# A change to a kernel

A Trainium2 kernel in Tile. Each change is traced through the code before it is run; then its result is given, and at the end why.

## The inputs

From the reference program:

~~~python
kernel_name = 'mk_cond_resid_d2_seqx_1024_8a9c8b'
def setup_inputs(seed: int = 0):
    np.random.seed(seed)
    _w = jnp.asarray
    def _rec_inputs():
        import jax
        import jax.numpy as jnp
        _rk = jax.random.key(seed)
        x = -0.000125 + 0.9999 * jax.random.normal(jax.random.fold_in(_rk, 1), (64, 256, 1024), jnp.float32)
        _lenS = 256 - jax.random.randint(jax.random.fold_in(_rk, 7), (64,), 0, max(1, 256 // 4) + 1, jnp.int32)
        _lenS2 = 256 - jax.random.randint(jax.random.fold_in(_rk, 8), (64,), 0, max(1, 256 // 4) + 1, jnp.int32)
        cond_1024 = (-0.00493535 + 1.00056 * jax.random.normal(jax.random.fold_in(_rk, 11), (64, 1024), jnp.float32))
        return x, cond_1024
    x, cond_1024 = _rec_inputs()
    def _L0_cond_setup():
        import jax, jax.numpy as jnp
        import numpy as np
        N, T, D, H = (64, 512, 1024, 1024)
        key = jax.random.key(seed)
        k1, k2, k3, k4 = jax.random.split(key, 4)
        x = jax.random.normal(k1, (N, T, D), dtype=jnp.float32)
        h0 = jax.random.normal(k2, (N, H), dtype=jnp.float32)
        Wx = jax.random.normal(k3, (D, H), dtype=jnp.float32) / np.sqrt(D)
        Wh = jax.random.normal(k4, (H, H), dtype=jnp.float32) / np.sqrt(H)
        b = jnp.zeros((H,), dtype=jnp.float32)
        return {'x': x, 'h0': h0, 'Wx': Wx, 'Wh': Wh, 'b': b}
    _L0_cond_all = _L0_cond_setup()
    _L0_cond_in = {k: v for k, v in _L0_cond_all.items() if k in ('Wx', 'Wh', 'b', )}
    del _L0_cond_all
    def _L1_cond_setup():
        import jax, jax.numpy as jnp
        import numpy as np
        INV_SQRT2 = 0.7071067811865476
        key = jax.random.key(seed)
        k1, k2, k3, k4 = jax.random.split(key, 4)
        B, N, d = (8, 4096, 1024)
        scale = 1.0 / np.sqrt(d)
        return {'v': jax.random.normal(k1, (B, N, d), dtype=jnp.float32), 'q_pool': jax.random.normal(k2, (B, d), dtype=jnp.float32), 'W1': jax.random.normal(k3, (d, d), dtype=jnp.float32) * scale, 'b1': jnp.zeros((d,), dtype=jnp.float32), 'W2': jax.random.normal(k4, (d, d), dtype=jnp.float32) * scale, 'b2': jnp.zeros((d,), dtype=jnp.float32)}
    _L1_cond_all = _L1_cond_setup()
    _L1_cond_in = {k: v for k, v in _L1_cond_all.items() if k in ('W1', 'b1', 'W2', 'b2', )}
    del _L1_cond_all
    return {
        "x": x,
        "cond_1024": cond_1024,
        "L0_cond_Wx": _L0_cond_in["Wx"],
        "L0_cond_Wh": _L0_cond_in["Wh"],
        "L0_cond_b": _L0_cond_in["b"],
        "L1_cond_W1": _L1_cond_in["W1"],
        "L1_cond_b1": _L1_cond_in["b1"],
        "L1_cond_W2": _L1_cond_in["W2"],
        "L1_cond_b2": _L1_cond_in["b2"],
    }
~~~

## The kernel

This version passes the check below.

~~~python
from contextlib import ExitStack
import numpy as np
import concourse.bacc as bacc
import concourse.bass as bass
import concourse.tile as tile
from concourse import mybir
from concourse._compat import with_exitstack
from concourse.bass_utils import run_bass_kernel_spmd
F32 = mybir.dt.float32
F32R = mybir.dt.float32r
I32 = mybir.dt.int32
BF16 = mybir.dt.bfloat16
AF = mybir.ActivationFunctionType
ALU = mybir.AluOpType
N, T, D = 64, 256, 1024
P = 128
R = 32
Q = P // R
B = D // P
G = N // R
F = D // Q
W = G * F
E = F // 2
KB = B // 2
S = 2
M = 3
NP = T // S
HALF = 512
HIGH = -(1 << 12)
UP = float(1 << 12)
DOWN = 1.0 / UP
WARM = 6
LATE = 3
AHEAD = 2
ALONE = LATE + B + 1
RINGS = 1024
@with_exitstack
def tile_cond_resid(
    ctx: ExitStack,
    tc: tile.TileContext,
    xT: bass.AP,
    xN: bass.AP,
    condT: bass.AP,
    wx: bass.AP,
    wh: bass.AP,
    w1T: bass.AP,
    w2T: bass.AP,
    b: bass.AP,
    b1: bass.AP,
    b2: bass.AP,
    yT: bass.AP,
):
    nc = tc.nc
    const = ctx.enter_context(tc.tile_pool(name="const", bufs=1))
    wpool = ctx.enter_context(tc.tile_pool(name="weights", bufs=B))
    slabs = ctx.enter_context(tc.tile_pool(name="slabs", bufs=AHEAD + 4))
    split = ctx.enter_context(tc.tile_pool(name="split", bufs=1))
    xwpool = ctx.enter_context(tc.tile_pool(name="xw", bufs=3))
    work = ctx.enter_context(tc.tile_pool(name="work", bufs=2))
    sums = ctx.enter_context(tc.tile_pool(name="sums", bufs=1))
    dram = ctx.enter_context(tc.tile_pool(name="dram", bufs=2, space=bass.MemoryType.DRAM))
    one_pool = ctx.enter_context(tc.tile_pool(name="acc1", bufs=1, space=bass.MemoryType.PSUM))
    pairs = {}
    def slab(name: str):
        return slabs.tile([P, D], F32, tag="slab", name=name)
    def load_x(i: int):
        pairs[i] = slab(f"x{i}")
        return nc.sync.dma_start(out=pairs[i], in_=xT[i])
    def high_bits(v, name: str):
        t = split.tile([P, D], I32, tag="high", name=name)
        nc.vector.tensor_scalar(out=t, in0=v.bitcast(I32), scalar1=HIGH, scalar2=None, op0=ALU.bitwise_and)
        return t[:].bitcast(F32)
    def sums_tile(name: str):
        return wpool.tile([P, D], F32, tag="t", bufs=3 * KB // 2, name=name)
    def load_weight(k: int):
        raw = sums_tile(f"wx{k}") if k < 3 * KB // 2 else slab(f"wx{k}")
        (nc.sync if k else nc.scalar).dma_start(out=raw, in_=wx[k])
        return raw
    def split_weight(raw, k: int) -> list:
        w0 = high_bits(raw[:], f"wx_high{k}")
        three = [wpool.tile([P, D], F32R, tag=f"wx{i}", name=f"wx{i}_{k}") for i in range(3)]
        nc.scalar.copy(three[0], w0)
        nc.vector.tensor_sub(three[1], raw, w0)
        w1 = three[1][:].bitcast(F32)
        nc.vector.scalar_tensor_tensor(out=three[2], in0=w1, scalar=-UP, in1=w0, op0=ALU.mult, op1=ALU.add)
        nc.scalar.activation(three[1], w1, AF.Copy, scale=UP)
        return three
    def load_bias(v: bass.AP, pool, tag: str, name: str):
        t = pool.tile([P, G, F], F32, tag=tag, name=name)
        for q in range(Q):
            for g in range(G):
                nc.sync.dma_start(out=t[q * R : (q + 1) * R, g, :], in_=v[q : q + 1, :].broadcast_to((R, F)))
        return t[:].rearrange("p g f -> p (g f)")
    def halves(w):
        v = w[:].rearrange("p (q c e) -> p c q e", q=Q, c=2)
        return v[:, 0], v[:, 1]
    class StrassenWeight:
        def __init__(self, raw: list):
            b11, b12, b21, b22 = ([halves(v)[c] for v in raw[r * KB : (r + 1) * KB]] for r in range(2) for c in range(2))
            self.b12 = b12
            self.sides = {1: b11, 2: b21, 3: b22, 7: b12}
        def new(self, i: int, a: list, b: list) -> None:
            out = self.sides[i] = []
            for k in range(KB):
                if k % 2 == 0:
                    two = sums_tile(f"t{i}_{k}")[:].rearrange("p (k q e) -> p k q e", k=2, q=Q)
                out.append(two[:, k % 2])
                nc.vector.tensor_sub(out[k], a[k], b[k])
        def first(self) -> None:
            self.new(5, self.b12, self.sides[1])
        def second(self) -> None:
            self.new(6, self.sides[3], self.sides[5])
        def third(self) -> None:
            b = self.sides
            for k in range(KB):
                nc.vector.tensor_sub(self.b12[k], b[3][k], self.b12[k])
        def fourth(self) -> None:
            self.new(4, self.sides[2], self.sides[6])
    def strassen_product(out, a, i: int, first: bool = False) -> None:
        for k in range(KB):
            for q in range(Q):
                nc.tensor.matmul(
                    out=out[q * R : (q + 1) * R],
                    lhsT=a[:, k * R : (k + 1) * R],
                    rhs=wh_s.sides[i][k][:, q],
                    start=first and k == 0,
                    stop=k == KB - 1,
                    skip_group_check=True,
                    tile_position=(0, q * R),
                )
    def plain_product(ps, vT, w, k: int, of=None, start: bool = True, stop: bool = True) -> None:
        for g in range(G):
            col = of(g) if of else (g * B + k) * R
            for q in range(Q):
                nc.tensor.matmul(
                    out=ps[q * R : (q + 1) * R, g * F : (g + 1) * F],
                    lhsT=vT[:, col : col + R],
                    rhs=w[:, q * F : (q + 1) * F],
                    start=start and k == 0 and g == 0,
                    stop=stop and k == B - 1,
                    skip_group_check=True,
                    tile_position=(0, q * R),
                )
    def strassen_sides(hT, t: int):
        a11, a12, a21, a22 = (hT[:, i * E : (i + 1) * E] for i in range(4))
        s = sums.tile([P, 4, E], F32, tag="s", name=f"s{t}")
        nc.vector.tensor_add(s[:, 0], a21, a22)
        nc.vector.tensor_sub(s[:, 2], a11, a21)
        nc.vector.tensor_sub(s[:, 1], s[:, 0], a11)
        nc.vector.tensor_sub(s[:, 3], a12, s[:, 1])
        return {1: a11, 2: a12, 3: s[:, 3], 4: a22, 5: s[:, 0], 6: s[:, 1], 7: s[:, 2]}
    def flat(v):
        return v[:].rearrange("p i e -> p (i e)")
    def put(xw, t: int):
        acc = bank("acc", f"acc{t}")
        nc.scalar.copy(acc, flat(xw))
        return acc
    def h_product(acc, a: dict, t: int):
        m16, m57 = (bank(f"m{i}", f"m{i}_{t}") for i in (16, 57))
        m16, m5, m7 = m16[:, :E], m57[:, :E], m57[:, E : 2 * E]
        part = [acc[:, i * E : (i + 1) * E] for i in range(3)]
        y = sums.tile([P, 4, E], F32, tag="y", name=f"y{t}")
        u = sums.tile([P, E], F32, tag="u", name=f"u{t}")
        strassen_product(m16, a[1], 1, True)
        nc.scalar.copy(y[:, 0], m16)
        strassen_product(part[0], a[2], 2) if t != S else None
        strassen_product(m5, a[5], 5, True)
        strassen_product(m16, a[6], 6)
        nc.scalar.copy(u, m16)
        strassen_product(m7, a[7], 7)
        strassen_product(part[0], a[2], 2) if t == S else None
        if t == 1:
            for k in range(B - 2, B):
                gate_block(k)
        nc.vector.tensor_add(
            y[:, 1:3], m57[:, : 2 * E].rearrange("p (i e) -> p i e", i=2), u[:].unsqueeze(1).broadcast_to((P, 2, E))
        )
        nc.vector.tensor_add(y[:, 3], m7, y[:, 1])
        strassen_product(part[2], a[4], 4)
        strassen_product(part[1], a[3], 3)
        h = work.tile([P, W], F32, tag="h", bufs=1, name=f"h{t}")
        nc.vector.tensor_add(h, acc, flat(y))
        return h
    def bank(tag: str, name: str):
        return one_pool.tile([P, HALF], F32, tag=tag, name=name)
    def x_matmul(acc, v, which: int, h: int, k: int, start=False, stop=False) -> None:
        nc.tensor.matmul(
            out=acc[h],
            lhsT=v[:, k * P : (k + 1) * P],
            rhs=wx_s[k][which][:, h * HALF : (h + 1) * HALF],
            start=start and k == 0,
            stop=stop and k == B - 1,
        )
    class XWork:
        def __init__(self, i: int):
            self.i, x = i, pairs[i]
            self.high = high_bits(x[:], f"x_high{i}")
        def split(self) -> None:
            self.low()
            self.difference()
        def low(self) -> None:
            i, x = self.i, pairs[self.i]
            self.x1 = split.tile([P, D], F32R, tag="x1", name=f"x1_{i}")
            nc.vector.tensor_sub(self.x1, x, self.high)
        def difference(self) -> None:
            i = self.i
            self.x2 = split.tile([P, D], F32R, tag="x2", name=f"x2_{i}")
            nc.vector.scalar_tensor_tensor(
                out=self.x2, in0=self.high, scalar=1.0 + DOWN, in1=pairs[i], op0=ALU.mult, op1=ALU.subtract
            )
        def cast(self) -> None:
            self.x0 = split.tile([P, D], F32R, tag="x0", name=f"x0_{self.i}")
            nc.scalar.copy(self.x0, self.high)
        def begin(self) -> None:
            self.mixed = [bank(f"mixed{h}", f"mixed{h}_{self.i}") for h in range(2)]
            self.main = [bank(f"main{h}", f"main{h}_{self.i}") for h in range(2)]
        def take_mixed(self) -> None:
            self.sum = split.tile([P, D], F32, tag="sum", name=f"sum_{self.i}")
            for h in range(2):
                s = self.sum[:, h * HALF : (h + 1) * HALF]
                nc.scalar.activation(s, self.mixed[h], AF.Copy, scale=-1.0)
                nc.gpsimd.tensor_add(s, s, b_row[:, h * HALF : (h + 1) * HALF])
        def block(self, k: int) -> None:
            for h in range(2):
                x_matmul(self.main, self.x0, 0, h, k, start=True)
            for h in range(2):
                x_matmul(self.mixed, self.x2, 2, h, k, True, True)
            for h in range(2):
                x_matmul(self.main, self.x1, 1, h, k, stop=True)
        def whole(self) -> None:
            self.begin()
            for h in range(2):
                for k in range(B):
                    x_matmul(self.mixed, self.x2, 2, h, k, True, True)
            for h in range(2):
                for k in range(B):
                    x_matmul(self.main, self.x1, 1, h, k, start=True)
            for h in range(2):
                for k in range(B):
                    x_matmul(self.main, self.x0, 0, h, k, stop=True)
        def first(self) -> None:
            self.cast()
            self.begin()
            def low() -> None:
                for k in range(B):
                    x_matmul(self.main, self.x1, 1, 0, k, start=True)
            low() if self.i == 2 else None
            for h in range(2):
                for k in range(B):
                    x_matmul(self.mixed, self.x2, 2, h, k, True, True)
            self.take_mixed()
            low() if self.i > 2 else None
        def second(self) -> None:
            for k in range(B):
                x_matmul(self.main, self.x1, 1, 1, k, start=True)
            for h in range(2):
                for k in range(B):
                    x_matmul(self.main, self.x0, 0, h, k, stop=True)
        def finish(self) -> list:
            for h in range(2):
                self.finish_half(h)
            return self.relay()
        def finish_half(self, h: int) -> None:
            v = self.sum[:, h * HALF : (h + 1) * HALF]
            nc.vector.scalar_tensor_tensor(
                out=v, in0=self.main[h], scalar=1.0 + DOWN, in1=v, op0=ALU.mult, op1=ALU.add
            )
        def relay(self) -> list:
            return self.reload(self.store()[0])
        def store(self):
            d = dram.tile([P, D], F32, tag="sum_d", name=f"sum_d{self.i}")
            return d, nc.sync.dma_start(out=d, in_=self.sum)
        def reload(self, d, late: bool = False) -> list:
            d = d[:].rearrange("(s g m) (q f) -> s q m g f", s=S, g=G, q=Q)
            xw = []
            for s in range(S):
                name = f"xw{self.i * S + s}"
                if late and (self.i * S + s) % 4 == 3:
                    t = const.tile([P, 4, E], F32, tag="h0T", name=name)
                else:
                    t = xwpool.tile([P, 4, E], F32, tag="xw", name=name)
                for q in range(Q):
                    nc.sync.dma_start(
                        out=t[q * R : (q + 1) * R].rearrange("m (g c) e -> m g (c e)", g=G), in_=d[s, q]
                    )
                xw.append(t)
            return xw
    h0T = const.tile([P, W], F32, tag="h0T", name="h0T")
    b_row = const.tile([P, D], F32, tag="b_row", name="b_row")
    wx_raw = [load_weight(0)]
    pairs[0] = slab("x0")
    for part in (slice(0, 2 * P), slice(2 * P, D)):
        nc.sync.dma_start(out=pairs[0][:, part], in_=xT[0][:, part])
        if part.start == 0:
            wx_raw.append(load_weight(1))
    load_x(1)
    wx_raw += [load_weight(k) for k in range(2, B)]
    nc.sync.dma_start(out=h0T, in_=condT)
    wx_s, wh_raw = [], []
    for k in range(B):
        wh_raw.append(wpool.tile([P, D], F32, tag="wh", name=f"wh_{k}"))
        nc.sync.dma_start(out=wh_raw[k], in_=wh[k])
    b_n = load_bias(b.rearrange("o (q f) -> (o q) f", q=Q), xwpool, "xw", "b_n")
    nc.sync.dma_start(out=b_row, in_=b.broadcast_to((P, D)))
    load_x(2)
    ctx.enter_context(tc.manual_schedule(engines={mybir.EngineType.PE}))
    in_order = ExitStack()
    in_order.enter_context(tc.manual_schedule(engines={mybir.EngineType.DVE, mybir.EngineType.Activation}))
    idle = const.tile([P, W], BF16, tag="spare", name="idle")
    nc.vector.memset(idle, 0.0)
    for _ in range(WARM):
        nc.tensor.matmul(out=bank("m16", "unused"), lhsT=idle[:, :P], rhs=idle, start=True, stop=True)
    acc, acc1, gate_ps = bank("acc", "acc0"), bank("m57", "acc1_raw"), bank("gate", "gate_ps1")
    def x_block(k: int) -> None:
        for s, ps in enumerate((acc, acc1)):
            plain_product(ps, pairs[0], wx_raw[k], k, lambda g: (k * S + s) * N + g * R, stop=s == 1)
    def h_block(k: int) -> None:
        plain_product(acc, h0T, wh_raw[k], k, start=False)
    w1 = []
    def load_w1(k: int) -> None:
        w1.append(sums_tile(f"w1_{k}") if k < 3 * KB // 2 else slab(f"w1_{k}"))
        nc.sync.dma_start(out=w1[k], in_=w1T[k])
    def split_block(k: int) -> None:
        wx_s.append(split_weight(wx_raw[k], k))
    def gate_block(k: int) -> None:
        plain_product(gate_ps, h0T, w1[k], k)
    for k in range(B):
        x_block(k)
        split_block(k)
        if k == 0:
            now = XWork(1)
            now.split()
            now.cast()
            now.begin()
        if k in (3, 5):
            now.block(k // 4)
    for k in range(B):
        load_w1(k)
    for k in range(B):
        h_block(k)
    b1_n = load_bias(b1, const, "spare", "b1_n")
    def gate_hidden(z):
        tc.keep_in_program_order(nc.vector.tensor_add(z, gate_ps, z))
        s = work.tile([P, W], F32, tag="h", bufs=1, name="s1")
        nc.scalar.activation(s, z, AF.Sigmoid)
        nc.vector.tensor_mul(s, s, z)
        g1T = const.tile([P, W], F32, tag="factor", name="g1T")
        nc.vector.transpose(g1T, s)
        return g1T
    def gate_factor(z):
        nc.vector.tensor_add(z, gate_ps, z)
        nc.scalar.activation(z, z, AF.Sigmoid)
        factor = const.tile([P, W], F32, tag="factor", name="factor")
        nc.vector.transpose(factor, z)
        nc.vector.tensor_scalar_add(factor, factor, 2.0)
        return factor
    def blocks(v):
        return v[:].rearrange("p (g b m) -> p g b m", g=G, b=B)
    def x_step(t: int):
        x = pairs[t // S][:].rearrange("p (b s g m) -> p s g b m", b=B, s=S, g=G)
        return x[:, t % S]
    def of_step(x, s: int):
        return x[:].rearrange("p (b s g m) -> p s g b m", b=B, s=S, g=G)[:, s]
    def scale(x, s: int) -> None:
        nc.gpsimd.tensor_mul(of_step(x, s), of_step(x, s), blocks(factor))
    h = work.tile([P, W], F32, tag="h", bufs=1, name="h0")
    nc.vector.tensor_add(h, acc, b_n)
    kept, again, factor = [], [], None
    for t in range(ALONE):
        i, s = divmod(t, S)
        if s == 0 and t:
            xw = xw_next
        if t:
            h = h_product(acc, sides, t)
        hT = work.tile([P, W], F32, tag="hT", name=f"hT{t}")
        nc.scalar.activation(h, h, AF.Tanh)
        nc.vector.transpose(hT, h)
        sides = strassen_sides(hT, t)
        if t == 0:
            acc = bank("acc", "acc1")
            nc.vector.tensor_add(acc, acc1, b_n)
            for k in range(2, B):
                if k == B - 1:
                    for j in range(4):
                        gate_block(j)
                now.block(k)
            now.take_mixed()
            for k in range(4, B - 2):
                gate_block(k)
            later = XWork(2)
            wh_s = StrassenWeight(wh_raw)
            wh_s.first()
            wh_s.second()
            wh_s.third()
            wh_s.fourth()
            xw_next = now.finish()
            later.split()
        elif s == 0:
            acc = put(xw[1], t + 1)
            now.second()
            later = XWork(i + 2)
            later.split()
            xw_next = now.finish()
        if s == 1 and t + 1 < ALONE:
            now = later
            now.first()
            acc = put(xw_next[0], t + 1)
        if t == 1:
            in_order.close()
        if t == 2:
            g1T = gate_hidden(b1_n)
            b2_n = load_bias(b2, const, "h0T", "b2_n")
        x = pairs[i]
        if t == 0:
            hT0 = hT
        elif t == 1:
            for r, v in enumerate((hT0, hT)):
                tc.keep_in_program_order(nc.gpsimd.tensor_add(of_step(x, r), of_step(x, r), blocks(v)))
        elif t + 1 < ALONE:
            nc.gpsimd.tensor_add(of_step(x, s), of_step(x, s), blocks(hT))
        if LATE <= t < LATE + B:
            k = t - LATE
            if k == 0:
                gate_ps = bank("gate", "gate_ps2")
            w2 = slab(f"w2_{k}")
            nc.sync.dma_start(out=w2, in_=w2T[k])
            plain_product(gate_ps, g1T, w2, k)
            if k == B - 1:
                factor = gate_factor(b2_n)
        if t + 1 == ALONE:
            break
        if factor is not None:
            scale(x, s)
        elif s == S - 1:
            kept.append(dram.tile([P, D], F32, tag="kept", bufs=(LATE + B) // S, name=f"kept{i}"))
            nc.sync.dma_start(out=kept[i], in_=x)
        if s == S - 1:
            del pairs[i]
        if s == S - 1 or t + 2 == ALONE:
            load_x(i + 3)
    ctx.enter_context(
        tc.manual_schedule(
            engines={
                mybir.EngineType.DVE,
                mybir.EngineType.Activation,
                mybir.EngineType.Pool,
                mybir.EngineType.SP,
            }
        )
    )
    xws = {ALONE // S: xw_next}
    def quad(v, j: int):
        return v[:, j * E : (j + 1) * E]
    def put_part(t: int, j: int):
        part = bank(("acc", "m57", "gate")[j], f"acc{t}_{j}")[:, :E]
        nc.scalar.copy(part, xws[t // S][t % S][:, j])
        return part
    def residual(t: int, hT) -> None:
        v = x_step(t)
        nc.vector.tensor_add(v, v, blocks(hT))
    def not_ahead_of(dma, ins) -> None:
        tc.add_manual_dep(
            dma.ins,
            ins.ins.name,
            mybir.DependencyInfo(mybir.DependencyClass.Sync, mybir.DependencyReason.DATA),
            reason="transfers stay out of the products of h",
        )
    def store_y(i: int) -> None:
        nc.sync.dma_start(out=yT[i], in_=pairs.pop(i))
    groups = [M] * ((T - ALONE) // M - 1) + [(T - ALONE) % M + M]
    done = [ALONE // S - 1]
    loaded = [i + 3]
    def load_next() -> None:
        k = loaded[0] + 1
        if k > done[0] + 5:
            return
        if k < NP:
            load_x(k)
        elif k == NP:
            ends.append(slab("ends"))
            nc.sync.dma_start(out=ends[0][:, :W], in_=xN)
        loaded[0] = k
    def store_done(t: int) -> None:
        while (done[0] + 1) * S <= t + 1:
            store_y(done[0])
            done[0] += 1
    def beside_x(t: int, later, coming, scaled: list, end: int, mark):
        if later:
            d, dma = later.store()
            not_ahead_of(dma, mark)
        fresh = loaded[0] < NP
        load_next()
        if later:
            xws[later.i] = later.reload(d, True)
        now, half = coming, len(scaled) // 2
        many = now.i + 1 < NP and now.i <= end // S
        now.whole()
        residual(t, hT)
        for r in scaled[: half + 1]:
            scale(pairs[r // S], r % S)
        if many:
            store_done(scaled[half])
            load_next()
        now.take_mixed()
        if mark:
            accs[:] = [put_part(t + 1, j) for j in range(3)]
        def prepare():
            if now.i + 1 == NP:
                return None
            nxt = XWork(now.i + 1)
            nxt.difference()
            nxt.low()
            return nxt
        nxt = prepare()
        if not fresh and not factors:
            x_n, factor_n = ends[0][:, :W], ends[0][:, W:]
            nc.vector.transpose(factor_n, factor)
            nc.vector.tensor_mul(x_n, x_n, factor_n)
            factors.append(factor_n)
        now.finish_half(0)
        now.finish_half(1)
        for r in scaled[half + 1 :]:
            scale(pairs[r // S], r % S)
        kept_step()
        if now.i <= end // S:
            d, _ = now.store()
            store_done(t)
            xws[now.i] = now.reload(d, True)
            if many:
                now = nxt
                now.cast()
                now.whole()
                now.take_mixed()
                nxt = prepare()
                now.finish_half(0)
                now.finish_half(1)
                return now, nxt
            return None, nxt
        store_done(t)
        return now, nxt
    again = []
    def kept_step() -> None:
        n, odd = divmod(gaps[0], 2)
        gaps[0] += 1
        def at(v, n: int):
            return v[n // S].rearrange("p (b s n) -> p s b n", b=B, s=S)[:, n % S]
        if n > S * len(kept):
            return
        if odd and again:
            v = again[0][:].rearrange("p (b g m) -> p g b m", b=B, g=G)
            nc.gpsimd.tensor_mul(v, v, blocks(factor))
        if not odd:
            if again:
                v = again.pop()[:].rearrange("p (b n) -> p b n", b=B)
                nc.sync.dma_start(out=at(yT, n - 1), in_=v)
            if n < S * len(kept):
                again.append(const.tile([P, W], F32, tag="spare", name=f"again{n}"))
                v = again[0][:].rearrange("p (b n) -> p b n", b=B)
                nc.sync.dma_start(out=v, in_=at(kept, n))
    accs = [put_part(ALONE, j) for j in range(3)]
    ends, factors, gaps = [], [], [0]
    later.cast()
    later, coming = beside_x(t, None, later, [t], t + groups[0], None)
    first = ALONE
    for t in range(ALONE, T):
        i, s = divmod(t, S)
        final = t == T - 1
        last_of_group = t == first + groups[0] - 1
        xw = xws[i][s]
        m16, m5, m7 = (bank(tag, f"{tag}_h{t}")[:, :E] for tag in ("m16", "main0", "main1"))
        y = sums.tile([P, 4, E], F32, tag="y", name=f"y{t}")
        u = sums.tile([P, E], F32, tag="u", name=f"u{t}")
        h = work.tile([P, W], F32, tag="h", bufs=1, name=f"h{t}")
        hT = None if final else work.tile([P, W], F32, tag="hT", name=f"hT{t}")
        nxt = [None] * 3
        def tanh(j: int) -> None:
            nc.scalar.activation(quad(h, j), quad(h, j), AF.Tanh)
        def transpose(j: int) -> None:
            if not final:
                nc.vector.transpose(quad(hT, j), quad(h, j))
        def put_next(j: int) -> None:
            if not last_of_group:
                nxt[j] = put_part(t + 1, j)
        def times_factor(v: slice) -> None:
            nc.vector.tensor_mul(h[:, v], h[:, v], ends[0][:, W + v.start : W + v.stop])
        def plus_x(v: slice) -> None:
            nc.vector.tensor_add(h[:, v], h[:, v], ends[0][:, v])
            nc.sync.dma_start(out=yT[i][:, W + v.start : W + v.stop], in_=h[:, v])
        strassen_product(m16, sides[1], 1, True)
        nc.scalar.copy(y[:, 0], m16)
        if t == first and coming is not None:
            coming.cast()
        strassen_product(accs[2], sides[4], 4)
        strassen_product(accs[0], sides[2], 2)
        strassen_product(m5, sides[5], 5, True)
        nc.vector.tensor_add(quad(h, 0), accs[0], y[:, 0])
        tanh(0)
        nc.vector.tensor_add(y[:, 3], m5, xw[:, 3])
        transpose(0)
        if final:
            times_factor(slice(0, E))
            plus_x(slice(0, E))
        elif t > T - 4:
            v = x_step(t - 1)
            nc.vector.tensor_mul(v, v, blocks(factor))
            store_y(i - 1) if t == T - S else None
        put_next(0)
        strassen_product(m16, sides[6], 6)
        mark = nc.scalar.copy(u, m16)
        nc.vector.tensor_add(y[:, 3], y[:, 3], u)
        nc.vector.tensor_add(y[:, 2], accs[2], u)
        put_next(2)
        strassen_product(m7, sides[7], 7, True)
        for o in (3, 2):
            nc.vector.tensor_add(quad(h, o), m7, y[:, o])
        tanh(3)
        tanh(2)
        nc.vector.tensor_add(y[:, 1], m5, u)
        transpose(3)
        strassen_product(accs[1], sides[3], 3)
        nc.vector.tensor_add(quad(h, 1), accs[1], y[:, 1])
        tanh(1)
        if final:
            times_factor(slice(F, W))
            times_factor(slice(E, F))
            plus_x(slice(E, F))
            plus_x(slice(F, W))
            break
        transpose(2)
        put_next(1)
        transpose(1)
        sides = strassen_sides(hT, t)
        accs = nxt
        if t == T - 2:
            last = slab("last")
            residual(t, hT)
            nc.vector.tensor_mul(blocks(last[:, :W]), x_step(t), blocks(factor))
            nc.sync.dma_start(out=yT[i][:, :W], in_=last[:, :W])
        elif last_of_group:
            group = range(first, t + 1)
            first = t + 1
            del groups[0]
            later, coming = beside_x(t, later, coming, list(group), t + groups[0], mark)
        else:
            residual(t, hT)
def kernel(x, cond_1024, L0_cond_Wx, L0_cond_Wh, L0_cond_b, L1_cond_W1, L1_cond_b1, L1_cond_W2, L1_cond_b2):
    def laid(a):
        return np.ascontiguousarray(np.asarray(a))
    def rows(w):
        return laid(np.asarray(w).reshape(Q, B, R, D).transpose(1, 0, 2, 3)).reshape(B, P, D)
    ins = {
        "xT": laid(np.asarray(x).reshape(N, NP, S, Q, B, R).transpose(1, 3, 5, 4, 2, 0)).reshape(NP, P, B * S * N),
        "xN": laid(np.asarray(x)[:, -1].reshape(G, R, Q, F).transpose(2, 1, 0, 3)).reshape(P, W),
        "condT": laid(np.asarray(cond_1024).reshape(G, R, Q, B, R).transpose(2, 4, 0, 3, 1)).reshape(P, W),
        "wx": rows(L0_cond_Wx),
        "wh": rows(L0_cond_Wh),
        "w1T": rows(np.asarray(L1_cond_W1).T),
        "w2T": rows(np.asarray(L1_cond_W2).T),
        "b": laid(L0_cond_b).reshape(1, D),
        "b1": laid(L1_cond_b1).reshape(Q, F),
        "b2": laid(L1_cond_b2).reshape(Q, F),
    }
    nc = bacc.Bacc("TRN2", target_bir_lowering=False, num_devices=1, dynamic_dma_scratch_size=RINGS)
    args = [nc.dram_tensor(name, a.shape, F32, kind="ExternalInput").ap() for name, a in ins.items()]
    args.append(nc.dram_tensor("yT", (NP, P, B * S * N), F32, kind="ExternalOutput").ap())
    with tile.TileContext(nc) as tc:
        tile_cond_resid(tc, *args)
    r = run_bass_kernel_spmd(nc, [ins], core_ids=[0])
    yT = r.results[0]["yT"]
    y = np.empty((G, R, NP, S, Q, B, R), np.float32)
    y[:, :, :-1] = yT[:-1].reshape(NP - 1, Q, R, B, S, G, R).transpose(5, 6, 0, 4, 1, 3, 2)
    y[:, :, -1] = yT[-1].reshape(Q, R, S, G, B, R).transpose(3, 5, 2, 0, 4, 1)
    y = y.reshape(N, T, D)
    y[:, -1] = yT[-1].reshape(Q, R, S, G, F)[:, :, 1].transpose(2, 1, 0, 3).reshape(N, D)
    return y
~~~

## The check

Each version is built for the chip and then run in the instruction-level simulator with its race detector on. The run must end, and the outputs must be finite and agree with the reference within bounds. A version can fail by a data race, a semaphore race, a deadlock, NaN or inf, wrong values, a read of memory that it has not written, or a refusal by the build. The simulator fills memory that was never written with NaN and refuses most reads of bytes that still belong to an earlier tile. Tile gives a tile its slot at its first write; tiles of one tag take their slots in the order in which the code first writes them, while other ready work may be reordered; a deadlock over slots is found when the kernel is built. The race detector takes semaphore waits and drains, with what follows from them, as order. Queue order serves between TensorE's matmuls and transposes, except in the row-tile case below; on another engine it does not order a compute instruction's write after an earlier compute instruction's read, whatever the distance. It also counts as data races, when nothing orders them, two engines on one PSUM bank and 32-partition quadrant, reads included; two matmuls from different row tiles of one tiling mode into one bank and quadrant; and two Pool instructions in which different Q7 cores both read or both write the same 16 partitions, the cores being counted from each operand's start partition. A wait on an engine's compute instruction covers its earlier compute instructions. Most reads of SBUF or PSUM bytes last written under another tensor's name are refused, padding included.

## Change 1, to the kernel above

~~~diff
--- before.py
+++ after.py
@@ -26,6 +26,7 @@
 M = 3
 NP = T // S
 HALF = 512
+HP = P // 2
 HIGH = -(1 << 12)
 UP = float(1 << 12)
 DOWN = 1.0 / UP
@@ -229,15 +230,21 @@
                 x_matmul(self.main, self.x1, 1, h, k, stop=True)
         def whole(self) -> None:
             self.begin()
-            for h in range(2):
-                for k in range(B):
-                    x_matmul(self.mixed, self.x2, 2, h, k, True, True)
-            for h in range(2):
-                for k in range(B):
-                    x_matmul(self.main, self.x1, 1, h, k, start=True)
-            for h in range(2):
-                for k in range(B):
-                    x_matmul(self.main, self.x0, 0, h, k, stop=True)
+            for turned in range(2):
+                for acc, v, which in ((self.mixed, self.x2, 2), (self.main, self.x1, 1), (self.main, self.x0, 0)):
+                    for k in range(B):
+                        for r in range(2):
+                            h = r ^ turned
+                            rows = slice(r * HP, (r + 1) * HP)
+                            nc.tensor.matmul(
+                                out=acc[h],
+                                lhsT=v[rows, k * P : (k + 1) * P],
+                                rhs=wx_s[k][which][rows, h * HALF : (h + 1) * HALF],
+                                start=not turned and k == 0 and which > 0,
+                                stop=turned == 1 and k == B - 1 and which != 1,
+                                skip_group_check=True,
+                                tile_position=(r * HP, 0),
+                            )
         def first(self) -> None:
             self.cast()
             self.begin()
~~~

### Trace

1. The diff, hunk by hunk.
- Hunk 1: adds `HP = P // 2` = 64.
- Hunk 2: rewrites `XWork.whole`. The 48 matmuls with K = 128 become 96 matmuls with K = 64, in row tiles `(0, 0)` and `(64, 0)`. Touched: PSUM tags `mixed0`, `mixed1`, `main0`, `main1`; SBUF operands `x0`, `x1`, `x2` and `wx_s[k][which]`, sliced by `rows`; the flags `start` and `stop`; `skip_group_check=True`. No pool, tag or size changes.

2. Shapes and operands. `lhsT=v[rows, k * P : (k + 1) * P]` is [64, 128], `rhs` is [64, 512], `out=acc[h]` is [128, 512] fp32, exactly one 2 KiB bank. For r = 0 both operands start at partition 0 and the tile is `(0, 0)`; for r = 1 both start at 64 and the tile is `(64, 0)`. The output starts at PSUM partition 0, column position 0. The Trainium skill, "TensorE: Matmul & The Clock Gate", requires the tile position to match the operands' start partitions, at 0, 32, 64 or 96; 0 and 64 meet that. The operands are float32r. On float32r with a 64-row tile the Trainium skill does not say, so no refusal follows from the printed lines.

3. Who writes the bytes read. `self.x1` is written whole by `tensor_sub(self.x1, x, self.high)`, `self.x2` by the `scalar_tensor_tensor` in `difference`, `self.x0` by `nc.scalar.copy(self.x0, self.high)`, each over all 128 partitions. `wx_s[k]` comes from `split_weight`, also [128, 1024]. Partitions 0–63 and 64–127 are both written under the names read. `cast()` precedes every `whole()`: `later.cast()` before the first `beside_x`, `coming.cast()` at `t == first`, `now.cast()` in the `many` branch.

4. The loop by hand, `turned = 0`, so h = r.
- Group `mixed`, which = 2: k = 0, r = 0 writes `mixed[0]` from rows 0–63, `start` true; k = 0, r = 1 writes `mixed[1]` from rows 64–127, `start` true; k = 1..7 accumulate.
- Group `main`, `x1`, which = 1: k = 0 starts `main[0]` (tile 0) and `main[1]` (tile 64).
- Group `main`, `x0`, which = 0: `which > 0` is false, so it accumulates.
In this pass bank h is written only by row tile h·64. Two neighbouring matmuls always go to different banks.

5. `turned = 1`, h = r ^ 1, `start` always false.
- `mixed`: r = 0 writes `mixed[1]` from rows 0–63, r = 1 writes `mixed[0]` from rows 64–127; `stop` at k = 7.
- `main`, `x1`: r = 0 into `main[1]`, r = 1 into `main[0]`; `which != 1` false, no stop.
- `main`, `x0`: same banks, `stop` at k = 7.

6. Are the sums complete? `mixed[0]` gets rows 0–63 in the first pass and rows 64–127 in the second, for k = 0..7, always with columns `0:512` of `wx_s[k][2]`. `mixed[1]` gets rows 64–127 and then 0–63, columns `512:1024`. `main[h]` gets both halves for `x1` and for `x0`. Each bank receives `start` once, on its first matmul, which writes all 128 partitions and all 512 columns, so every written-bit is set before the first accumulation, and no later `start` clears it. In program order the values equal the old ones up to the order of fp32 additions.

7. Does one bank take writes from two row tiles? Number the matmuls of one call 1 to 96.
- `mixed[0]`: tile 0 at 1, 3, ..., 15; tile 64 at 50, 52, ..., 64.
- `mixed[1]`: tile 64 at 2, ..., 16; tile 0 at 49, ..., 63.
- `main[0]`: tile 0 at 17, ..., 47; tile 64 at 66, ..., 96.
- `main[1]`: tile 64 at 18, ..., 48; tile 0 at 65, ..., 95.
All four banks are written by both row tiles of the same 64×128 tiling mode, on all four quadrants. The first crossing is matmul 49 (tile 0, `mixed[1]`) after matmul 16 (tile 64, `mixed[1]`).

8. What orders 49 after 16? The Trainium skill, "PSUM — Partial Sum Buffer", states that different row tiles cannot access one bank at the same time and that software must synchronise them. The check accepts queue order between TensorE's matmuls and transposes except between matmuls from different row tiles of one tiling mode into one bank and quadrant, and there counts as order only semaphore waits and drains, with what follows from them. Tile gives two TensorE instructions queue order only, so it puts no wait between 16 and 49 for the bank.

9. Can a wait placed for another reason cover matmul 16? Such a wait would have to be on TensorE between 17 and 49, on an instruction that itself follows a TensorE instruction at or after 16.
- Matmuls 17 and 18 first write `main[0]` and `main[1]`, and may wait for the slots' release: the readers of the earlier tiles of tags `main0` and `main1`. In the first call those are `finish_half` of the earlier `XWork`; later the adds on `m5` and `m7`. These depend on matmuls before matmul 1.
- Matmul 17 needs `x1`, matmul 33 needs `x0`; their writers depend on `self.high` and on the release of the previous `x1`, `x0`, again matmuls before this call.
- `take_mixed` reads `mixed[h]` only after the last write, 63 or 64; nothing on another engine reads these banks between 16 and 49.
- TensorE is under `tc.manual_schedule(engines={mybir.EngineType.PE})`, so no foreign matmul with a wait of its own is placed inside the call.
No chain of waits leads from 16 to 49. The 32 matmuls in between are distance, and distance is not an order for the detector.

10. When is it met? `ALONE` = 3 + 8 + 1 = 12. The loop over `t in range(ALONE)` uses `block`, `first` and `second`, all unchanged. `whole()` first runs in `beside_x(t, None, later, [t], ...)` after step 11, so the pair appears there and in every later call.

11. Remaining places. The old order finished `mixed` at matmul 16 of 48; now it finishes at 64 of 96, and `take_mixed` waits longer, through Tile's dependency on the writes. The first writes keep the order `mixed0`, `mixed1`, `main0`, `main1`, all inside `whole()`, so slot demands are those of before and no cycle is added. The removed loops held no explicit waits. The next `strassen_product` into `main0` goes to a new tile, released after `finish_half`, which waits on TensorE. Space is unchanged.

12. Weighing. Operands, flags and sums are right, and no refusal by the build follows from the printed lines. The fault of steps 7 to 9 is present on every schedule: matmuls of row tiles 0 and 64 write the same bank and quadrants with only queue order between them. The forecast is a data race, reported at the first `whole()`, between the tile-0 matmul into `mixed[1]` at `turned = 1`, k = 0 and the earlier tile-64 matmuls into that bank.

Verdict before the run: it fails with a data race (chance of passing: 10 in 100).

### Result

The version failed with a data race.

~~~text
PsumBankConflict: PSUM bank conflict (core 0): PE WRITE(mixed1_7_2620) and the earlier PE WRITE(mixed1_7_2620) both use PSUM bank 5, partitions 0-31, and nothing orders them: the earlier instruction is PE instruction #1868 and engine PE is only synchronized with PE instructions through #1852. PSUM collision: two Tensor Engine matmuls from different row tiles (stationary operands at SBUF partitions 64 and 0, tiling mode 64x128) write the same PSUM bank quadrant (partitions 0-127 and 0-127) without ordering. The PE array runs different row tiles of one tiling mode concurrently; on trn2 this is NRT error 1004 (PSUM_COLLISION) at 4 or more fp32 columns per matmul and silently wrong sums at 1-2 columns.
Prior Instruction I-2638 :  PE Matmult out=[dt.float32@mixed1_7_2620_set:[[512, 128], [1, 512]]] in=[dt.float32r@wx2_7_373_set+66048:[[1024, 64], [1, 512]], dt.float32r@x2_7_2442_set+66432:[[1024, 64], [1, 128]]] start_tensor_calc=False stop_tensor_calc=False tile_size=(64, 128) tile_position=(64, 0) 
Current Instruction I-2671 :  PE Matmult out=[dt.float32@mixed1_7_2620_set:[[512, 128], [1, 512]]] in=[dt.float32r@wx2_0_174_set+512:[[1024, 64], [1, 512]], dt.float32r@x2_7_2442_set:[[1024, 64], [1, 128]]] start_tensor_calc=False stop_tensor_calc=False tile_size=(64, 128) tile_position=(0, 0) 
~~~

## Trying a fix

Steps 7 to 9 found it: I-2638, PE #1868, is matmul 16 (tile 64, `mixed1`), I-2671 is matmul 49 (tile 0); PE is synchronized only through #1852, just before the call. All four banks need a completion wait between passes; every other bank is taken, so separate banks do not fit.

~~~diff
--- before.py
+++ after.py
@@ -232,4 +232,7 @@
             self.begin()
             for turned in range(2):
+                if turned:
+                    for ps in (*self.mixed, *self.main):
+                        nc.scalar.copy(ps[:, :1], ps[:, :1])
                 for acc, v, which in ((self.mixed, self.x2, 2), (self.main, self.x1, 1), (self.main, self.x0, 0)):
                     for k in range(B):
@@ -242,5 +245,5 @@
                                 rhs=wx_s[k][which][rows, h * HALF : (h + 1) * HALF],
                                 start=not turned and k == 0 and which > 0,
-                                stop=turned == 1 and k == B - 1 and which != 1,
+                                stop=k == B - 1 and which != 1,
                                 skip_group_check=True,
                                 tile_position=(r * HP, 0),
~~~

Each in-place copy waits for its bank's last first-pass matmul and rewrites column 0 unchanged; the first second-pass matmul there overlaps it and waits for the copy. Thus both row tiles are ordered in all four banks, without new storage. Stopping and then accumulating without `start` follows `m16`. Remaining risks are a refusal of the in-place PSUM copy, or some unforeseen dependency in the ordered ScalarE queue. The copies depend only on earlier work, so a pass is likely. Chance of passing: 87 in 100.

The patched version passed the check.

The run confirms that the copies cure the race for the check; the patched version was not run on a chip. By the code, copies of `mixed[1]` and `main[1]` alone would order all four banks: matmul 49 would wait for 16 and matmul 65 for 48, and each wait covers the earlier matmuls. The `stop` edit was not tested alone. "every other bank is taken" is too strong: all eight tags are in use, but `m16` holds nothing still needed during `whole()`.

## Why change 1 failed

The deciding rule is the one that step 8 cites: different row tiles may not use one bank at once, and software must synchronise them. Before the change, `whole()` used K = 128 matmuls over all rows, so there were no two row tiles to order.

A true overlap at 512 columns gives error 1004 on the chip; whether matmuls 33 apart overlap there is not run.

The trace in hindsight. Steps 7 to 9 decided it. `mixed1_7` belongs to the first `whole()` call, as step 10 said. One detail of step 9 is too broad: the second `whole()` of a `beside_x` call, in its `many` branch, again finds `finish_half` of the `XWork` before it as the reader of `main0` and `main1`, not the adds on `m5` and `m7`. Those reads too depend on matmuls before the call, so the conclusion of step 9 stands. Step 2 left float32r on a 64-row tile open: the build accepted it (`tile_size=(64, 128)`). The patched version keeps the same slices and `start` flags and sets `stop` at the end of both passes, which supports the sums of step 6 in the simulator only. Step 8 rested on how Tile treats two TensorE instructions, not on a printed line; the message bears it out.

To carry over. When a change lets matmuls from different row tiles of one tiling mode write one PSUM bank and quadrant, list for each such bank which row tiles write it and in what order. Wherever the row tile changes, look for a drain, or for a semaphore wait on TensorE before the later write, on an instruction that itself follows the last write of the earlier row tile. Queue order and distance do not take its place.
